# A change to a kernel

A Trainium2 kernel in Tile. Each change is traced through the code before it is run; then its result is given, and at the end why.

## The inputs

From the reference program:

~~~python
kernel_name = 'mk_xattn_ffn_d2_seqx_r8_ca89b7'
~~~

The reference program's inputs, by name, type and shape:

~~~text
x: float32 [64, 128, 128]
fside_BxSxS_0: float32 [64, 128, 128]
ctx_1024: float32 [64, 120, 128]
L0_xattn_Wq: float32 [128, 128]
L0_xattn_bq: float32 [128]
L0_xattn_Wk: float32 [128, 128]
L0_xattn_bk: float32 [128]
L0_xattn_Wv: float32 [128, 128]
L0_xattn_bv: float32 [128]
L0_xattn_Wp: float32 [128, 128]
L0_xattn_bp: float32 [128]
L0_ffn_wqkv: float32 [24, 128]
L0_ffn_w1: float32 [8, 704, 128]
L0_ffn_w2: float32 [8, 128, 352]
L1_xattn_W_q: float32 [128, 128]
L1_xattn_b_q: float32 [128]
L1_xattn_W_k: float32 [128, 128]
L1_xattn_b_k: float32 [128]
L1_xattn_W_v: float32 [128, 128]
L1_xattn_b_v: float32 [128]
L1_xattn_W_o: float32 [128, 128]
L1_xattn_b_o: float32 [128]
L1_ffn_Wg: float32 [8, 128]
L1_ffn_bg: float32 [8]
L1_ffn_W1: float32 [8, 64, 128]
L1_ffn_W2: float32 [8, 128, 64]
~~~

## The kernel

This version passes the check below.

~~~python
from contextlib import ExitStack
import concourse.bass as bass
import concourse.tile as tile
from concourse import mybir
from concourse.masks import make_identity
from concourse._compat import with_exitstack
F32 = mybir.dt.float32
AF = mybir.ActivationFunctionType
ALU = mybir.AluOpType
AX = mybir.AxisListType
PSUM = bass.MemoryType.PSUM
ET = mybir.EngineType
ORDERED = {ET.PE, ET.Activation, ET.DVE}
B = 64
GB = 4
NG = B // GB
S = 128
D = 128
H = 16
HD = 8
NV = 2
NS = 4
KF = 128
KC = 120
E = 8
F = 352
FCH = ((0, 128), (128, 128), (256, 96))
R = 64
EPS = 1e-5
SCALE = HD ** -0.5
BIG = 3.0e38
@with_exitstack
def transformer_kernel(ctx, tc, a, out):
    nc = tc.nc
    const = ctx.enter_context(tc.tile_pool(name="const", bufs=1))
    resid = ctx.enter_context(tc.tile_pool(name="resid", bufs=1))
    xg = []
    for g in range(NG):
        t = resid.tile([S, GB, D], F32, name=f"x_{g}", tag=f"x_{g}")
        xg.append(t)
    def load_x(g):
        nc.sync.dma_start(
            xg[g], a["x"][g * GB : (g + 1) * GB].rearrange("b p d -> p b d")
        )
    for g in range(4):
        load_x(g)
    ident = const.tile([128, 128], F32, name="ident")
    make_identity(nc, ident)
    eps = const.tile([128, 1], F32, name="eps")
    nc.vector.memset(eps, EPS)
    def load_const(name, shape, src):
        t = const.tile(shape, F32, name=f"c_{name}", tag=f"c_{name}")
        nc.sync.dma_start(t, src)
        return t
    def load_row(name, n):
        return load_const(name, [128, n], a[name].partition_broadcast(128))
    def attention_weights(p):
        return dict(
            wq=load_const(p + "wq", [D, NV, 128], a[p + "wq"]),
            wk=load_const(p + "wk", [D, NV, 128], a[p + "wk"]),
            wv=load_const(p + "wv", [D, D], a[p + "wv"]),
            wo=load_const(p + "wo", [D, D], a[p + "wo"]),
            bq=load_const(p + "bq", [128, NS], a[p + "bq"]),
            bk=load_const(p + "bk", [128, NV], a[p + "bk"]),
            bv=load_row(p + "bv", D),
            bo=load_row(p + "bo", D),
        )
    hmask = load_const("hmask", [128, 2], a["hmask"])
    l0 = attention_weights("a0_")
    stat = ctx.enter_context(tc.tile_pool(name="stat", bufs=4))
    rows = ctx.enter_context(tc.tile_pool(name="rows", bufs=2))
    class Norm:
        def __init__(self, n):
            self.mv = const.tile([S, B, 2], F32, name=f"mv_{n}", tag=f"mv_{n}")
            self.rstd = const.tile([S, B], F32, name=f"rstd_{n}", tag=f"rstd_{n}")
            self.n = n
        def stats(self, b):
            st = stat.tile([S, 6], F32, name="st", tag="st")
            nc.vector.bn_stats(st, xg[b // GB][:, b % GB, :])
            nc.vector.bn_aggr(self.mv[:, b, :], st)
        def roots(self, b0, b1):
            sd = stat.tile([S, B], F32, name="sd", tag="sd", bufs=2)
            nc.scalar.activation(
                sd[:, b0:b1], self.mv[:, b0:b1, 1], AF.Sqrt, bias=eps
            )
            nc.vector.reciprocal(self.rstd[:, b0:b1], sd[:, b0:b1])
        def transposed(self, g, pt, dst):
            for j in range(GB):
                b = g * GB + j
                xn = rows.tile([S, D], F32, name="xn", tag="xn", bufs=4)
                nc.vector.tensor_scalar(
                    xn, xg[g][:, j, :], self.mv[:, b, 0:1], self.rstd[:, b : b + 1],
                    ALU.subtract, ALU.mult,
                )
                nc.tensor.transpose(pt[:, j * S : (j + 1) * S], xn, ident)
            nc.scalar.copy(dst, pt)
    norms = [Norm(n) for n in range(4)]
    def attention(layer, w, norm, after, first):
        chunks = [(0, KF), (KF, KC)] if first else [(0, KC)]
        nc_ = len(chunks)
        nk = sum(n for _, n in chunks)
        n0 = chunks[0][1]
        with ExitStack() as es:
            keep = es.enter_context(tc.tile_pool(name=f"keep{layer}", bufs=1))
            work = es.enter_context(tc.tile_pool(name=f"work{layer}", bufs=2))
            ps_a = es.enter_context(tc.tile_pool(name=f"ps_a{layer}", bufs=3, space=PSUM))
            ps_b = es.enter_context(tc.tile_pool(name=f"ps_b{layer}", bufs=3, space=PSUM))
            ps_m = es.enter_context(tc.tile_pool(name=f"ps_m{layer}", bufs=2, space=PSUM))
            k2, vs, nm = [], [], []
            for s in range(2):
                k = keep.tile([128, NV, GB, nk], F32, name=f"k2_{s}", tag=f"k2_{s}")
                k2.append(k)
                cv = []
                for c, (_, n) in enumerate(chunks):
                    v = keep.tile([n, GB, H // 2, 2, 32], F32, name=f"v_{s}_{c}", tag=f"v_{s}_{c}")
                    if c == 0:
                        nc.gpsimd.memset(v, 0.0)
                        for i in range(2):
                            nc.gpsimd.memset(v[:, :, :, i, 16 * i + HD : 16 * i + HD + 1], 1.0)
                    cv.append(v)
                vs.append(cv)
                m = keep.tile([S, NS, 128], F32, name=f"nm_{s}", tag=f"nm_{s}")
                nc.gpsimd.memset(m, 0.0)
                nm.append(m)
            src, q4s, xnTs, ps_, pavs, pts, ots = {}, {}, {}, {}, {}, {}, {}
            def loads(g):
                s = g % 2
                n = KF if first else KC
                t = work.tile([D, GB, n], F32, name="kvT", tag="kvT")
                nc.sync.dma_start(t, a["fsideT" if first else "ctxT"][:, g * GB : (g + 1) * GB, :])
                src[g] = t
                if first:
                    for v in range(NV):
                        nc.sync.dma_start(
                            k2[s][:, v, :, KF:], a["ctx_k"][:, v, g * GB : (g + 1) * GB, :]
                        )
                    nc.sync.dma_start(
                        vs[s][1].rearrange("k b h i w -> k b (h i w)"),
                        a["ctx_v"][:, g * GB : (g + 1) * GB, :],
                    )
            def mtile():
                return ps_m.tile([128, 512], F32, name="ps_m", tag="ps_m")
            def prep_x(g):
                xnT = work.tile([D, GB * S], F32, name="xnT", tag="xnT", bufs=1)
                norm.transposed(g, mtile(), xnT)
                xnTs[g] = xnT
                q4s[g] = work.tile([128, GB, NS, S], F32, name="q4", tag="q4")
            def prep_q(g, v):
                pq = mtile()
                nc.tensor.matmul(pq, lhsT=w["wq"][:, v, :], rhs=xnTs[g], start=True, stop=True)
                for i in range(2):
                    s = 2 * v + i
                    nc.scalar.activation(
                        q4s[g][:, :, s, :], pq.rearrange("p (b q) -> p b q", b=GB),
                        AF.Identity, bias=w["bq"][:, s : s + 1], scale=hmask[:, i : i + 1],
                    )
            def prep_k(g, v):
                pk = mtile()
                nc.tensor.matmul(
                    pk[:, : GB * n0], lhsT=w["wk"][:, v, :],
                    rhs=src[g].rearrange("d b k -> d (b k)"), start=True, stop=True,
                )
                nc.scalar.activation(
                    k2[g % 2][:, v, :, 0:n0], pk[:, : GB * n0].rearrange("p (b k) -> p b k", b=GB),
                    AF.Identity, bias=w["bk"][:, v : v + 1],
                )
            def prep_v(g):
                kvT = src.pop(g)
                pv = mtile()
                for j in range(GB):
                    nc.tensor.matmul(
                        pv[:n0, j * D : (j + 1) * D], lhsT=kvT[:, j, :], rhs=w["wv"],
                        start=True, stop=True,
                    )
                pv5 = pv[:n0, :].rearrange("k (b h i d) -> k b h i d", b=GB, i=2, d=HD)
                bv5 = w["bv"][:n0, :].rearrange("k (h i d) -> k h i d", i=2, d=HD)
                for i in range(2):
                    nc.vector.tensor_tensor(
                        vs[g % 2][0][:, :, :, i, 16 * i : 16 * i + HD], pv5[:, :, :, i, :],
                        bv5[:, :, i, :].unsqueeze(1).to_broadcast([n0, GB, H // 2, HD]),
                        ALU.add,
                    )
                nc.gpsimd.tensor_tensor(
                    xg[g], xg[g], w["bo"].unsqueeze(1).to_broadcast([S, GB, D]), ALU.add
                )
            def prep(g, step):
                if step == 0:
                    prep_x(g)
                    prep_q(g, 0)
                elif step == 1:
                    prep_q(g, 1)
                    prep_k(g, 0)
                elif step == 2:
                    prep_k(g, 1)
                    prep_v(g)
            def max_bank(b, ra, v):
                g, j = divmod(b, GB)
                r = slice(32 * ra, 32 * ra + 32)
                slots = range(2 * v, 2 * v + 2) if first else range(NS)
                pa = ps_a.tile([S, len(slots), nk], F32, name="ps_a", tag="ps_a")
                def mm(u, s):
                    nc.tensor.matmul(
                        pa[:, u, :], lhsT=q4s[g][r, j, s, :], rhs=k2[g % 2][r, s // 2, j, :],
                        start=True, stop=True,
                    )
                half = len(slots) // 2
                parts = [
                    lambda p=p: [mm(u, s) for u, s in enumerate(slots) if u // half == p]
                    for p in range(2)
                ]
                def reduce():
                    nc.vector.tensor_reduce(
                        nm[b % 2][:, slots[0] : slots[-1] + 1, 32 * ra + 16], pa, AX.X, ALU.max,
                        negate=True,
                    )
                return parts, reduce
            def score_bank(b, ra, c):
                g, j = divmod(b, GB)
                k0, n = chunks[c]
                r = slice(32 * ra, 32 * ra + 32)
                pb = ps_b.tile([128, 512], F32, name="ps_b", tag="ps_b")
                def mm(v):
                    nc.tensor.matmul(
                        pb[:n, v * 256 : (v + 1) * 256],
                        lhsT=k2[g % 2][r, v, j, k0 : k0 + n],
                        rhs=q4s[g][r, j, 2 * v : 2 * v + 2, :].rearrange("p s q -> p (s q)"),
                        start=True, stop=True,
                    )
                def exp():
                    nc.scalar.activation(ps_[b][:n, c, ra, :], pb[:n], AF.Exp, scale=SCALE)
                return [lambda: mm(0), lambda: mm(1)], exp
            def round_(ba, bc, rnd):
                one, two = ((0, 2), (1, 3)) if rnd % 2 == 0 else ((1, 3), (0, 2))
                left = [max_bank(ba, ra, rnd // 2) for ra in one] if ba is not None else []
                right = [score_bank(bc, ra, rnd // 2) for ra in two] if bc is not None else []
                banks = [x for pair in zip(left, right) for x in pair] if left and right else left + right
                for u in range(2):
                    for parts, _ in banks:
                        parts[u]()
                for _, after_ in banks:
                    after_()
            def shift(b):
                g, j = divmod(b, GB)
                pm = mtile()
                for s in range(NS):
                    nc.tensor.transpose(pm[:, s * S : (s + 1) * S], nm[b % 2][:, s, :], ident)
                q = q4s[g][:, j, :, :].rearrange("p s q -> p (s q)")
                nc.vector.tensor_tensor(q, q, pm, ALU.add)
            def values(b, v):
                g, j = divmod(b, GB)
                if v == 0:
                    pavs[b] = mtile()
                pav = pavs[b]
                p = ps_[b]
                for i in range(2):
                    for c, (_, n) in enumerate(chunks):
                        for ra in range(4):
                            nc.tensor.matmul(
                                pav[32 * ra : 32 * ra + 32, v * S : (v + 1) * S],
                                lhsT=vs[g % 2][c][:, j, 4 * v + ra, i, :],
                                rhs=p[:n, c, ra, (2 * v + i) * S : (2 * v + i + 1) * S],
                                start=(i == 0 and c == 0), stop=(i == 1 and c == nc_ - 1),
                            )
            def out1(b):
                ov = rows.tile([128, NV * S], F32, name="ov", tag="ov")
                nc.scalar.copy(ov, pavs.pop(b)[:, : NV * S])
                ots[b] = ov
            def out2(b):
                ov = ots.pop(b)
                pt = mtile()
                for v in range(NV):
                    nc.tensor.transpose(pt[:, v * 128 : (v + 1) * 128], ov[:, v * S : (v + 1) * S], ident)
                pt = pt[:, : NV * 128].rearrange("q (h w) -> q h w", w=16)
                rs = stat.tile([S, H], F32, name="rs", tag="rs")
                nc.vector.reciprocal(rs, pt[:, :, HD])
                o = rows.tile([S, H, HD], F32, name="o", tag="o")
                nc.vector.tensor_tensor(
                    o, pt[:, :, 0:HD], rs.unsqueeze(2).to_broadcast([S, H, HD]), ALU.mult
                )
                pts[b] = o
            def out3(b):
                po = ps_m.tile([128, 2, D], F32, name="ps_o", tag="ps_m")
                nc.tensor.transpose(po[:, 0, :], pts[b].rearrange("q h d -> q (h d)"), ident)
                oT = rows.tile([D, S], F32, name="oT", tag="oT")
                nc.scalar.copy(oT, po[:, 0, :])
                pts[b] = po, oT
            def out4(b):
                g, j = divmod(b, GB)
                po, oT = pts.pop(b)
                nc.tensor.matmul(po[:, 1, :], lhsT=oT, rhs=w["wo"], start=True, stop=True)
                xr = xg[g][:, j, :]
                nc.vector.tensor_tensor(xr, xr, po[:, 1, :], ALU.add)
                after.stats(b)
            loads(0)
            yield
            for step in range(3):
                prep(0, step)
            nr = 4 if first else 2
            for it in range(B + 2):
                ba = it if it < B else None
                bc = it - 1 if 0 <= it - 1 < B else None
                bd = it - 2 if it >= 2 else None
                if bc is not None:
                    ps_[bc] = work.tile([128, nc_, 4, 512], F32, name="p", tag="p")
                def outs(k):
                    if bd is not None:
                        (out1, out2, out3, out4)[k](bd)
                if bd is not None:
                    values(bd, 0)
                    values(bd, 1)
                outs(0)
                if it % GB == 1 and it // GB + 1 < NG:
                    loads(it // GB + 1)
                for rnd in range(nr):
                    round_(ba, bc, rnd)
                    if nr == 4:
                        outs(rnd + 1) if rnd < 3 else None
                    else:
                        outs(rnd + 1)
                if ba is not None and it % GB and it // GB + 1 < NG:
                    prep(it // GB + 1, it % GB - 1)
                if nr == 2:
                    outs(3)
                if ba is not None:
                    shift(ba)
                ps_.pop(it - 2, None)
                yield
    def best(lg, n, pool):
        def tl(name, w=E):
            return pool.tile([S, n, w], F32, name=name, tag=name)
        def wide(x):
            return x.to_broadcast([S, n, E])
        order_b = order[:, 0:E].unsqueeze(1).to_broadcast([S, n, E])
        def first_at(l, m, name):
            eq = tl("eq")
            nc.vector.tensor_tensor(eq, l, wide(m), ALU.is_equal)
            nc.vector.tensor_tensor(eq, eq, order_b, ALU.mult)
            at = tl("at", 1)
            nc.vector.tensor_reduce(at, eq, AX.X, ALU.max)
            one = tl(name)
            nc.vector.tensor_tensor(one, order_b, wide(at), ALU.is_equal)
            return one
        m1, m2 = tl("m1", 1), tl("m2", 1)
        nc.vector.tensor_reduce(m1, lg, AX.X, ALU.max)
        one1 = first_at(lg, m1, "one1")
        cap = tl("cap")
        nc.vector.tensor_scalar(cap, one1, -BIG, BIG / 2.0, ALU.mult, ALU.add)
        rest = tl("rest")
        nc.vector.tensor_tensor(rest, lg, cap, ALU.min)
        nc.vector.tensor_reduce(m2, rest, AX.X, ALU.max)
        one2 = first_at(rest, m2, "one2")
        e2 = tl("e2", 1)
        nc.vector.tensor_tensor(e2, m2, m1, ALU.subtract)
        nc.scalar.activation(e2, e2, AF.Exp)
        s1, s2 = tl("s1", 1), tl("s2", 1)
        nc.vector.tensor_scalar(s1, e2, 1.0, None, ALU.add)
        nc.vector.reciprocal(s1, s1)
        nc.vector.tensor_tensor(s2, e2, s1, ALU.mult)
        nc.vector.tensor_tensor(one1, one1, wide(s1), ALU.mult)
        nc.vector.tensor_tensor(one2, one2, wide(s2), ALU.mult)
        return one1, one2
    order = const.tile([128, E], F32, name="order")
    for e in range(E):
        nc.vector.memset(order[:, e : e + 1], float(E - e))
    steps = attention(0, l0, norms[0], norms[1], True)
    next(steps)
    for b in range(4 * GB):
        norms[0].stats(b)
    norms[0].roots(0, 4 * GB)
    next(steps)
    for g in range(4, NG):
        load_x(g)
    l1 = attention_weights("a1_")
    w1 = load_const("w1T", [D, E, 2 * F], a["w1T"])
    w2 = const.tile([128, E, 3, D], F32, name="w2")
    for c, (f0, n) in enumerate(FCH):
        nc.sync.dma_start(
            w2[:n, :, c, :], a["w2T"][:, f0 : f0 + n, :].rearrange("e p d -> p e d")
        )
    wr0 = load_const("wqkvT", [D, 3 * E], a["wqkvT"])
    wr1 = load_const("wgT", [D, E], a["wgT"])
    bg = load_row("bg", E)
    lw1 = load_const("lw1T", [D, E * R], a["lw1T"])
    lw2 = load_const("lw2T", [128, 4, D], a["lw2T"].rearrange("(c p) d -> p c d", p=128))
    for b in range(4 * GB, B):
        norms[0].stats(b)
    norms[0].roots(4 * GB, B)
    with tc.manual_schedule(engines=ORDERED):
        for _ in steps:
            pass
    QT = 16
    gates = const.tile([S, B, E], F32, name="gates")
    def gated(x, g, po, e):
        for j in range(GB):
            b = g * GB + j
            nc.vector.scalar_tensor_tensor(
                x[:, j, :], po[:, j, :], gates[:, b, e : e + 1], x[:, j, :], ALU.mult, ALU.add
            )
    def routed(layer, norm, nlog, wr, xnTs, ps, to_logits):
        norm.roots(0, B)
        lt = []
        with tc.tile_pool(name=f"route{layer}", bufs=2) as rp:
            for q0 in range(0, B, QT):
                lg = rp.tile([S, QT, nlog], F32, name="lg", tag="lg")
                for g in range(q0 // GB, (q0 + QT) // GB):
                    norm.transposed(g, ps.tile([128, 512], F32, name="ps_x", tag="ps_x"), xnTs[g])
                    pl = ps.tile([S, GB, nlog], F32, name="ps_l", tag="ps_l")
                    for j in range(GB):
                        nc.tensor.matmul(
                            pl[:, j, :], lhsT=xnTs[g][:, j * S : (j + 1) * S], rhs=wr,
                            start=True, stop=True,
                        )
                    nc.vector.tensor_copy(lg[:, g * GB - q0 : g * GB - q0 + GB, :], pl)
                one1, one2 = best(to_logits(lg, rp), QT, rp)
                gt = gates[:, q0 : q0 + QT, :]
                nc.vector.tensor_tensor(gt, one1, one2, ALU.add)
    def logits0(mix, rp):
        n = QT
        q = mix[:, :, 0:E].unsqueeze(3).to_broadcast([S, n, E, E])
        k = mix[:, :, E : 2 * E].unsqueeze(2).to_broadcast([S, n, E, E])
        v = mix[:, :, 2 * E : 3 * E].unsqueeze(2).to_broadcast([S, n, E, E])
        p = rp.tile([S, n, E, E], F32, name="pp", tag="pp")
        r1 = rp.tile([S, n, E], F32, name="r1", tag="r1")
        r2 = rp.tile([S, n, E], F32, name="r2", tag="r2")
        nc.vector.tensor_tensor(p, q, k, ALU.mult)
        nc.vector.tensor_reduce(r1, p, AX.X, ALU.max)
        nc.vector.tensor_tensor(p, p, r1.unsqueeze(3).to_broadcast([S, n, E, E]), ALU.subtract)
        nc.scalar.activation(p, p, AF.Exp)
        nc.vector.tensor_reduce(r1, p, AX.X, ALU.add)
        nc.vector.tensor_tensor(p, p, v, ALU.mult)
        nc.vector.tensor_reduce(r2, p, AX.X, ALU.add)
        nc.vector.reciprocal(r1, r1)
        nc.vector.tensor_tensor(r2, r2, r1, ALU.mult)
        return r2
    def logits1(lg, rp):
        nc.vector.tensor_tensor(lg, lg, bg.unsqueeze(1).to_broadcast([S, QT, E]), ALU.add)
        return lg
    def transposed_tiles(pool):
        made = []
        for g in range(NG):
            t = pool.tile([D, GB * S], F32, name=f"xnT_{g}", tag=f"xnT_{g}")
            made.append(t)
        return made
    with ExitStack() as es:
        keep = es.enter_context(tc.tile_pool(name="keepf0", bufs=1))
        work = es.enter_context(tc.tile_pool(name="workf0", bufs=2))
        xnTs = transposed_tiles(keep)
        with tc.tile_pool(name="ps_r0", bufs=2, space=PSUM) as ps:
            routed(0, norms[1], 3 * E, wr0, xnTs, ps, logits0)
        ps_h = es.enter_context(tc.tile_pool(name="ps_h", bufs=3, space=PSUM))
        ps_o = es.enter_context(tc.tile_pool(name="ps_of0", bufs=2, space=PSUM))
        def hidden(g, e):
            hT = work.tile([128, 3, GB * S], F32, name="hT", tag="hT")
            for c, (f0, n) in enumerate(FCH):
                pa = ps_h.tile([128, 512], F32, name="pa", tag="pa")
                nc.tensor.matmul(pa[:n], lhsT=w1[:, e, f0 : f0 + n], rhs=xnTs[g], start=True, stop=True)
                pg = ps_h.tile([128, 512], F32, name="pg", tag="pg")
                nc.tensor.matmul(
                    pg[:n], lhsT=w1[:, e, F + f0 : F + f0 + n], rhs=xnTs[g], start=True, stop=True
                )
                sa = work.tile([128, GB * S], F32, name="sa", tag="sa", bufs=3)
                nc.scalar.activation(sa[:n], pa[:n], AF.Silu)
                nc.vector.tensor_tensor(hT[:n, c, :], sa[:n], pg[:n], ALU.mult)
            return hT
        def project(g, e, hT):
            po = ps_o.tile([S, GB, D], F32, name="po", tag="po")
            for j in range(GB):
                for c, (_, n) in enumerate(FCH):
                    nc.tensor.matmul(
                        po[:, j, :], lhsT=hT[:n, c, j * S : (j + 1) * S], rhs=w2[:n, e, c, :],
                        start=(c == 0), stop=(c == 2),
                    )
            gated(xg[g], g, po, e)
            if e == E - 1:
                for j in range(GB):
                    norms[2].stats(g * GB + j)
        pending = None
        for g in range(NG):
            for e in range(E):
                hT = hidden(g, e)
                if pending is not None:
                    project(*pending)
                pending = (g, e, hT)
        project(*pending)
    steps = attention(1, l1, norms[2], norms[3], False)
    next(steps)
    norms[2].roots(0, B)
    with tc.manual_schedule(engines=ORDERED):
        for _ in steps:
            pass
    with ExitStack() as es:
        keep = es.enter_context(tc.tile_pool(name="keepf1", bufs=1))
        work = es.enter_context(tc.tile_pool(name="workf1", bufs=2))
        xnTs = transposed_tiles(keep)
        with tc.tile_pool(name="ps_r1", bufs=2, space=PSUM) as ps:
            routed(1, norms[3], E, wr1, xnTs, ps, logits1)
        nc.vector.tensor_scalar(gates, gates, 2.0, None, ALU.mult)
        ps_h = es.enter_context(tc.tile_pool(name="ps_h1", bufs=3, space=PSUM))
        ps_o = es.enter_context(tc.tile_pool(name="ps_of1", bufs=4, space=PSUM))
        def lowrank(g):
            hT = work.tile([128, 4, GB * S], F32, name="hT", tag="hT")
            for c in range(4):
                ph = ps_h.tile([128, 512], F32, name="ph", tag="ph")
                nc.tensor.matmul(
                    ph, lhsT=lw1[:, c * 128 : (c + 1) * 128], rhs=xnTs[g], start=True, stop=True
                )
                nc.scalar.activation(hT[:, c, :], ph, AF.Gelu)
            return hT
        def finish(g, hT):
            for e in range(E):
                r = slice(R * (e % 2), R * (e % 2) + R)
                po = ps_o.tile([S, GB, D], F32, name="po", tag="po")
                for j in range(GB):
                    nc.tensor.matmul(
                        po[:, j, :], lhsT=hT[r, e // 2, j * S : (j + 1) * S], rhs=lw2[r, e // 2, :],
                        start=True, stop=True,
                    )
                gated(xg[g], g, po, e)
            nc.sync.dma_start(out[g * GB : (g + 1) * GB].rearrange("b p d -> p b d"), xg[g])
        pending = None
        for g in range(NG):
            hT = lowrank(g)
            if pending is not None:
                finish(*pending)
            pending = (g, hT)
        finish(*pending)
def _laid_out(inp):
    import numpy as np
    A = {k: np.asarray(v) for k, v in inp.items()}
    def padded_w(w):
        p = np.zeros((w.shape[0], NV, 4, 32), np.float32)
        p[..., : 2 * HD] = w.reshape(-1, NV, 4, 2 * HD)
        return p.reshape(-1, NV, 128)
    def slots_b(b):
        p = np.zeros((4, 32, NV, 2), np.float32)
        for i in range(2):
            p[:, i * HD : (i + 1) * HD, :, i] = b.reshape(NV, 4, 2, HD)[:, :, i].transpose(1, 2, 0)
        return p.reshape(128, NS)
    def keys_b(b):
        p = padded_w(b.reshape(1, D)).reshape(NV, 4, 32).copy()
        p[:, :, 2 * HD] = 1.0
        return p.reshape(NV, 128).T
    o = {"x": A["x"]}
    o["fsideT"] = A["fside_BxSxS_0"].transpose(2, 0, 1)
    c = A["ctx_1024"]
    o["ctxT"] = c.transpose(2, 0, 1)
    k = padded_w(c.reshape(B * KC, D)).reshape(B, KC, NV, 4, 32).copy()
    k[..., 2 * HD] = 1.0
    o["ctx_k"] = k.reshape(B, KC, NV, 128).transpose(3, 2, 0, 1)
    v = np.zeros((B, KC, H // 2, 2, 32), np.float32)
    for i in range(2):
        v[:, :, :, i, 16 * i : 16 * i + HD] = c.reshape(B, KC, H // 2, 2, HD)[:, :, :, i]
        v[:, :, :, i, 16 * i + HD] = 1.0
    o["ctx_v"] = v.reshape(B, KC, H * 32).transpose(1, 0, 2)
    m = np.zeros((4, 32, 2), np.float32)
    for i in range(2):
        m[:, i * HD : (i + 1) * HD, i] = 1.0
    o["hmask"] = m.reshape(128, 2)
    for p, l, names, tr in (
        ("a0_", "L0_xattn_", ("Wq", "bq", "Wk", "bk", "Wv", "bv", "Wp", "bp"), False),
        ("a1_", "L1_xattn_", ("W_q", "b_q", "W_k", "b_k", "W_v", "b_v", "W_o", "b_o"), True),
    ):
        wq, bq, wk, bk, wv, bv, wo, bo = (A[l + n] for n in names)
        if tr:
            wq, wk, wv, wo = wq.T, wk.T, wv.T, wo.T
        o[p + "wq"], o[p + "wk"] = padded_w(wq), padded_w(wk)
        o[p + "bq"], o[p + "bk"] = slots_b(bq), keys_b(bk)
        o[p + "wv"], o[p + "bv"] = wv, bv
        o[p + "wo"], o[p + "bo"] = wo, bo
    o["wqkvT"] = A["L0_ffn_wqkv"].T
    o["w1T"] = A["L0_ffn_w1"].transpose(2, 0, 1)
    o["w2T"] = A["L0_ffn_w2"].transpose(0, 2, 1)
    o["wgT"] = A["L1_ffn_Wg"].T
    o["bg"] = A["L1_ffn_bg"]
    o["lw1T"] = A["L1_ffn_W1"].transpose(2, 0, 1).reshape(D, E * R)
    o["lw2T"] = A["L1_ffn_W2"].transpose(0, 2, 1).reshape(E * R, D)
    return {k: np.ascontiguousarray(v) for k, v in o.items()}
def kernel(**inputs):
    import concourse.bacc as _bacc
    from concourse.bass_utils import run_bass_kernel_spmd as _run
    nc = _bacc.Bacc("TRN2", target_bir_lowering=False, num_devices=1)
    arrays, args = {}, {}
    for name, v in _laid_out(inputs).items():
        arrays[f"in_{name}"] = v
        args[name] = nc.dram_tensor(
            f"in_{name}", v.shape, mybir.dt.from_np(v.dtype), kind="ExternalInput"
        ).ap()
    out = nc.dram_tensor("out_x", (B, S, D), F32, kind="ExternalOutput").ap()
    with tile.TileContext(nc) as tc:
        transformer_kernel(tc, args, out)
    r = _run(nc, [arrays], core_ids=[0])
    return r.results[0]["out_x"]
~~~

## The check

Each version is built for the chip and then run in the instruction-level simulator with its race detector on. The run must end, and the outputs must be finite and agree with the reference within bounds. A version can fail by a data race, a semaphore race, a deadlock, NaN or inf, wrong values, a read of memory that it has not written, or a refusal by the build. The simulator fills memory that was never written with NaN and refuses most reads of bytes that still belong to an earlier tile. Tile gives a tile its slot at its first write; tiles of one tag take their slots in the order in which the code first writes them, while other ready work may be reordered; a deadlock over slots is found when the kernel is built.

## Change 1, to the kernel above

~~~diff
--- before.py
+++ after.py
@@ -5,6 +5,7 @@
 from concourse.masks import make_identity
 from concourse._compat import with_exitstack
 F32 = mybir.dt.float32
+I32 = mybir.dt.int32
 AF = mybir.ActivationFunctionType
 ALU = mybir.AluOpType
 AX = mybir.AxisListType
@@ -24,7 +25,10 @@
 KC = 120
 E = 8
 F = 352
-FCH = ((0, 128), (128, 128), (256, 96))
+NF = 3
+TT = 256
+CAP = B * S + TT
+NTL = (2 * B * S + E * (TT - 1)) // TT
 R = 64
 EPS = 1e-5
 SCALE = HD ** -0.5
@@ -84,16 +88,19 @@
                 sd[:, b0:b1], self.mv[:, b0:b1, 1], AF.Sqrt, bias=eps
             )
             nc.vector.reciprocal(self.rstd[:, b0:b1], sd[:, b0:b1])
-        def transposed(self, g, pt, dst):
+        def transposed(self, g, pt, dst, pool=rows, bufs=4):
+            made = []
             for j in range(GB):
                 b = g * GB + j
-                xn = rows.tile([S, D], F32, name="xn", tag="xn", bufs=4)
+                xn = pool.tile([S, D], F32, name="xn", tag="xn", bufs=bufs)
+                made.append(xn)
                 nc.vector.tensor_scalar(
                     xn, xg[g][:, j, :], self.mv[:, b, 0:1], self.rstd[:, b : b + 1],
                     ALU.subtract, ALU.mult,
                 )
                 nc.tensor.transpose(pt[:, j * S : (j + 1) * S], xn, ident)
             nc.scalar.copy(dst, pt)
+            return made
     norms = [Norm(n) for n in range(4)]
     def attention(layer, w, norm, after, first):
         chunks = [(0, KF), (KF, KC)] if first else [(0, KC)]
@@ -356,9 +363,7 @@
         nc.vector.tensor_scalar(s1, e2, 1.0, None, ALU.add)
         nc.vector.reciprocal(s1, s1)
         nc.vector.tensor_tensor(s2, e2, s1, ALU.mult)
-        nc.vector.tensor_tensor(one1, one1, wide(s1), ALU.mult)
-        nc.vector.tensor_tensor(one2, one2, wide(s2), ALU.mult)
-        return one1, one2
+        return one1, one2, s1, s2
     order = const.tile([128, E], F32, name="order")
     for e in range(E):
         nc.vector.memset(order[:, e : e + 1], float(E - e))
@@ -371,16 +376,15 @@
     for g in range(4, NG):
         load_x(g)
     l1 = attention_weights("a1_")
-    w1 = load_const("w1T", [D, E, 2 * F], a["w1T"])
-    w2 = const.tile([128, E, 3, D], F32, name="w2")
-    for c, (f0, n) in enumerate(FCH):
-        nc.sync.dma_start(
-            w2[:n, :, c, :], a["w2T"][:, f0 : f0 + n, :].rearrange("e p d -> p e d")
-        )
     wr0 = load_const("wqkvT", [D, 3 * E], a["wqkvT"])
     wr1 = load_const("wgT", [D, E], a["wgT"])
     bg = load_row("bg", E)
     lw1 = load_const("lw1T", [D, E * R], a["lw1T"])
+    upper = load_const("upper", [128, 128], a["upper"])
+    ones = load_const("ones", [128, 128], a["ones"])
+    steps256 = load_const("steps256", [1, CAP // TT], a["steps256"])
+    tiles = load_const("tiles", [1, NTL], a["tiles"])
+    first_row = load_row("first_row", E)
     lw2 = load_const("lw2T", [128, 4, D], a["lw2T"].rearrange("(c p) d -> p c d", p=128))
     for b in range(4 * GB, B):
         norms[0].stats(b)
@@ -389,31 +393,6 @@
         for _ in steps:
             pass
     QT = 16
-    gates = const.tile([S, B, E], F32, name="gates")
-    def gated(x, g, po, e):
-        for j in range(GB):
-            b = g * GB + j
-            nc.vector.scalar_tensor_tensor(
-                x[:, j, :], po[:, j, :], gates[:, b, e : e + 1], x[:, j, :], ALU.mult, ALU.add
-            )
-    def routed(layer, norm, nlog, wr, xnTs, ps, to_logits):
-        norm.roots(0, B)
-        lt = []
-        with tc.tile_pool(name=f"route{layer}", bufs=2) as rp:
-            for q0 in range(0, B, QT):
-                lg = rp.tile([S, QT, nlog], F32, name="lg", tag="lg")
-                for g in range(q0 // GB, (q0 + QT) // GB):
-                    norm.transposed(g, ps.tile([128, 512], F32, name="ps_x", tag="ps_x"), xnTs[g])
-                    pl = ps.tile([S, GB, nlog], F32, name="ps_l", tag="ps_l")
-                    for j in range(GB):
-                        nc.tensor.matmul(
-                            pl[:, j, :], lhsT=xnTs[g][:, j * S : (j + 1) * S], rhs=wr,
-                            start=True, stop=True,
-                        )
-                    nc.vector.tensor_copy(lg[:, g * GB - q0 : g * GB - q0 + GB, :], pl)
-                one1, one2 = best(to_logits(lg, rp), QT, rp)
-                gt = gates[:, q0 : q0 + QT, :]
-                nc.vector.tensor_tensor(gt, one1, one2, ALU.add)
     def logits0(mix, rp):
         n = QT
         q = mix[:, :, 0:E].unsqueeze(3).to_broadcast([S, n, E, E])
@@ -435,53 +414,197 @@
     def logits1(lg, rp):
         nc.vector.tensor_tensor(lg, lg, bg.unsqueeze(1).to_broadcast([S, QT, E]), ALU.add)
         return lg
-    def transposed_tiles(pool):
-        made = []
-        for g in range(NG):
-            t = pool.tile([D, GB * S], F32, name=f"xnT_{g}", tag=f"xnT_{g}")
-            made.append(t)
-        return made
+    def routed(layer, norm, nlog, wr, ps, to_logits, xnT_of, chosen, pool=rows, bufs=4):
+        norm.roots(0, B)
+        with tc.tile_pool(name=f"route{layer}", bufs=2) as rp:
+            for q0 in range(0, B, QT):
+                lg = rp.tile([S, QT, nlog], F32, name="lg", tag="lg")
+                made = []
+                for g in range(q0 // GB, (q0 + QT) // GB):
+                    xnT = xnT_of(g)
+                    made += norm.transposed(
+                        g, ps.tile([128, 512], F32, name="ps_x", tag="ps_x"), xnT, pool, bufs
+                    )
+                    pl = ps.tile([S, GB, nlog], F32, name="ps_l", tag="ps_l")
+                    for j in range(GB):
+                        nc.tensor.matmul(
+                            pl[:, j, :], lhsT=xnT[:, j * S : (j + 1) * S], rhs=wr,
+                            start=True, stop=True,
+                        )
+                    nc.vector.tensor_copy(lg[:, g * GB - q0 : g * GB - q0 + GB, :], pl)
+                chosen(q0, made, *best(to_logits(lg, rp), QT, rp), rp)
     with ExitStack() as es:
         keep = es.enter_context(tc.tile_pool(name="keepf0", bufs=1))
         work = es.enter_context(tc.tile_pool(name="workf0", bufs=2))
-        xnTs = transposed_tiles(keep)
+        hbm = es.enter_context(tc.tile_pool(name="hbm", bufs=1, space=bass.MemoryType.DRAM))
+        xs = hbm.tile([E * CAP, D], F32, name="xs", tag="xs")
+        ys = hbm.tile([E * CAP, D], F32, name="ys", tag="ys")
+        at = keep.tile([S, B, 2], I32, name="at", tag="at")
+        share = keep.tile([S, B, 2], F32, name="share", tag="share")
+        zero = keep.tile([S, TT], F32, name="zero", tag="zero")
+        nc.vector.memset(zero, 0.0)
+        filled = [first_row]
+        def dispatch(q0, made, one1, one2, s1, s2, rp):
+            m = rp.tile([S, QT, E], F32, name="m", tag="m")
+            nc.vector.tensor_tensor(m, one1, one2, ALU.add)
+            before = ps.tile([S, QT, E], F32, name="before", tag="before", bufs=1)
+            total = ps.tile([S, QT, E], F32, name="total", tag="total", bufs=1)
+            flat = m.rearrange("p q e -> p (q e)")
+            nc.tensor.matmul(before.rearrange("p q e -> p (q e)"), lhsT=upper, rhs=flat, start=True, stop=True)
+            nc.tensor.matmul(total.rearrange("p q e -> p (q e)"), lhsT=ones, rhs=flat, start=True, stop=True)
+            n = rp.tile([S, E, QT], F32, name="n", tag="n")
+            nc.vector.tensor_copy(n, total.rearrange("p q e -> p e q"))
+            sums = rp.tile([S, 1 + E * QT], F32, name="sums", tag="sums")
+            nc.vector.memset(sums[:, 0:1], 0.0)
+            nc.vector.tensor_tensor_scan(
+                sums[:, 1:], n.rearrange("p e q -> p (e q)"), zero[:, : E * QT], 0.0, ALU.add, ALU.add
+            )
+            low = sums[:, : E * QT].rearrange("p (e q) -> p e q", e=E)
+            high = sums[:, 1:].rearrange("p (e q) -> p e q", e=E)
+            start = rp.tile([S, E], F32, name="start", tag="start")
+            nc.vector.tensor_tensor(start, filled[-1], low[:, :, 0], ALU.subtract)
+            after = keep.tile([S, E], F32, name=f"filled_{q0}", tag=f"filled_{q0}")
+            nc.vector.tensor_tensor(after, start, high[:, :, QT - 1], ALU.add)
+            filled.append(after)
+            row = rp.tile([S, E, QT], F32, name="row", tag="row")
+            nc.vector.tensor_tensor(row, low, before.rearrange("p q e -> p e q"), ALU.add)
+            nc.vector.tensor_tensor(row, row, start.unsqueeze(2).to_broadcast([S, E, QT]), ALU.add)
+            for k, one in enumerate((one1, one2)):
+                nc.vector.tensor_tensor(one, one, row.rearrange("p e q -> p q e"), ALU.mult)
+                pos = rp.tile([S, QT], F32, name="pos", tag="pos")
+                nc.vector.tensor_reduce(pos, one, AX.X, ALU.add)
+                nc.vector.tensor_copy(at[:, q0 : q0 + QT, k], pos)
+            nc.vector.tensor_copy(share[:, q0 : q0 + QT, 0:1], s1)
+            nc.vector.tensor_copy(share[:, q0 : q0 + QT, 1:2], s2)
+            for j in range(QT):
+                for k in range(2):
+                    nc.gpsimd.indirect_dma_start(
+                        xs, bass.IndirectOffsetOnAxis(at[:, q0 + j, k : k + 1], 0), made[j], None
+                    )
+        def xnT_of(g):
+            return work.tile([D, GB * S], F32, name="xnT", tag="xnT")
         with tc.tile_pool(name="ps_r0", bufs=2, space=PSUM) as ps:
-            routed(0, norms[1], 3 * E, wr0, xnTs, ps, logits0)
-        ps_h = es.enter_context(tc.tile_pool(name="ps_h", bufs=3, space=PSUM))
+            nc.sync.dma_start(
+                xs[E * CAP - TT :].rearrange("(h p) d -> p h d", p=S),
+                zero.rearrange("p (h d) -> p h d", h=2),
+            )
+            routed(0, norms[1], 3 * E, wr0, ps, logits0, xnT_of, dispatch, keep, 2 * QT)
+        def small(name, shape, dt=F32):
+            return keep.tile(shape, dt, name=name, tag=name)
+        top = filled[-1][0:1, :]
+        count = small("count", [1, E])
+        nc.vector.tensor_tensor(count, top, first_row[0:1, :], ALU.subtract)
+        used = small("used", [1, E, CAP // TT])
+        shape = [1, E, CAP // TT]
+        nc.vector.tensor_tensor(
+            used, count.unsqueeze(2).to_broadcast(shape), steps256.unsqueeze(1).to_broadcast(shape),
+            ALU.is_gt,
+        )
+        nt = small("nt", [1, E])
+        nc.vector.tensor_reduce(nt, used, AX.X, ALU.add)
+        begin = small("begin", [1, 1 + E])
+        nc.vector.memset(begin[:, 0:1], 0.0)
+        nc.vector.tensor_tensor_scan(begin[:, 1:], nt, zero[0:1, :E], 0.0, ALU.add, ALU.add)
+        shape = [1, NTL, E]
+        ge = small("ge", shape)
+        begin_b = begin[:, :E].unsqueeze(1).to_broadcast(shape)
+        nc.vector.tensor_tensor(ge, tiles.unsqueeze(2).to_broadcast(shape), begin_b, ALU.is_ge)
+        te, tb, tr = small("te", [1, NTL]), small("tb", [1, NTL]), small("tr", [1, NTL])
+        nc.vector.tensor_reduce(te, ge, AX.X, ALU.add)
+        nc.vector.tensor_scalar(te, te, 1.0, None, ALU.subtract)
+        nc.vector.tensor_tensor(ge, ge, begin_b, ALU.mult)
+        nc.vector.tensor_reduce(tb, ge, AX.X, ALU.max)
+        nc.vector.tensor_tensor(tr, tiles, tb, ALU.subtract)
+        nc.vector.tensor_scalar(tr, tr, float(TT), float(B * S), ALU.mult, ALU.min)
+        nc.vector.tensor_scalar(tb, te, float(CAP), None, ALU.mult)
+        nc.vector.tensor_tensor(tr, tr, tb, ALU.add)
+        te_i, tr_i, top_i = small("te_i", [1, NTL], I32), small("tr_i", [1, NTL], I32), small("top_i", [1, E], I32)
+        nc.vector.tensor_copy(te_i, te)
+        nc.vector.tensor_copy(tr_i, tr)
+        nc.vector.tensor_copy(top_i, top)
+        def value(ap, most):
+            return nc.values_load(
+                ap, engines=(ET.SP,), min_val=0, max_val=most,
+                skip_runtime_bounds_check_because="it is clamped where it is made",
+            )
+        for e in range(E):
+            r = value(top_i[:, e : e + 1], E * CAP - TT)
+            nc.sync.dma_start(
+                xs[bass.ds(r, TT)].rearrange("(h p) d -> p h d", p=S),
+                zero.rearrange("p (h d) -> p h d", h=2),
+            )
+        ps_x = es.enter_context(tc.tile_pool(name="ps_x0", bufs=2, space=PSUM))
+        ps_h = es.enter_context(tc.tile_pool(name="ps_h", bufs=4, space=PSUM))
         ps_o = es.enter_context(tc.tile_pool(name="ps_of0", bufs=2, space=PSUM))
-        def hidden(g, e):
-            hT = work.tile([128, 3, GB * S], F32, name="hT", tag="hT")
-            for c, (f0, n) in enumerate(FCH):
-                pa = ps_h.tile([128, 512], F32, name="pa", tag="pa")
-                nc.tensor.matmul(pa[:n], lhsT=w1[:, e, f0 : f0 + n], rhs=xnTs[g], start=True, stop=True)
-                pg = ps_h.tile([128, 512], F32, name="pg", tag="pg")
-                nc.tensor.matmul(
-                    pg[:n], lhsT=w1[:, e, F + f0 : F + f0 + n], rhs=xnTs[g], start=True, stop=True
-                )
-                sa = work.tile([128, GB * S], F32, name="sa", tag="sa", bufs=3)
-                nc.scalar.activation(sa[:n], pa[:n], AF.Silu)
-                nc.vector.tensor_tensor(hT[:n, c, :], sa[:n], pg[:n], ALU.mult)
-            return hT
-        def project(g, e, hT):
-            po = ps_o.tile([S, GB, D], F32, name="po", tag="po")
-            for j in range(GB):
-                for c, (_, n) in enumerate(FCH):
+        rows_of, w_of, x_of, xT_of, hT_of = {}, {}, {}, {}, {}
+        def fetch(t):
+            e = value(te_i[:, t : t + 1], E - 1)
+            r = value(tr_i[:, t : t + 1], E * CAP - TT)
+            rows_of[t] = r
+            w = work.tile([128, NF, 3 * 128], F32, name="we", tag="we", bufs=4)
+            nc.sync.dma_start(
+                w.rearrange("p c f -> p (c f)"), a["w12"][bass.ds(e, 1)].rearrange("e p f -> p (e f)")
+            )
+            x = work.tile([S, 2, D], F32, name="xe", tag="xe", bufs=4)
+            nc.sync.dma_start(x, xs[bass.ds(r, TT)].rearrange("(h p) d -> p h d", p=S))
+            w_of[t], x_of[t] = w, x
+        def turn(t):
+            x = x_of.pop(t)
+            pt = ps_x.tile([D, TT], F32, name="pt", tag="pt")
+            for h in range(2):
+                nc.tensor.transpose(pt[:, h * S : (h + 1) * S], x[:, h, :], ident)
+            xT = work.tile([D, TT], F32, name="xT", tag="xT")
+            nc.scalar.copy(xT, pt)
+            xT_of[t] = xT
+        def hidden(t):
+            w, xT = w_of[t], xT_of.pop(t)
+            hT = work.tile([128, NF, TT], F32, name="hT", tag="hT")
+            for c in range(NF):
+                ph = ps_h.tile([128, 2, TT], F32, name="ph", tag="ph")
+                for u in range(2):
                     nc.tensor.matmul(
-                        po[:, j, :], lhsT=hT[:n, c, j * S : (j + 1) * S], rhs=w2[:n, e, c, :],
-                        start=(c == 0), stop=(c == 2),
-                    )
-            gated(xg[g], g, po, e)
-            if e == E - 1:
-                for j in range(GB):
-                    norms[2].stats(g * GB + j)
-        pending = None
-        for g in range(NG):
-            for e in range(E):
-                hT = hidden(g, e)
-                if pending is not None:
-                    project(*pending)
-                pending = (g, e, hT)
-        project(*pending)
+                        ph[:, u, :], lhsT=w[:, c, u * 128 : (u + 1) * 128], rhs=xT, start=True, stop=True
+                    )
+                sa = work.tile([128, TT], F32, name="sa", tag="sa", bufs=3)
+                nc.scalar.activation(sa, ph[:, 0, :], AF.Silu)
+                nc.vector.tensor_tensor(hT[:, c, :], sa, ph[:, 1, :], ALU.mult)
+            hT_of[t] = hT
+        def project(t):
+            w, hT = w_of.pop(t), hT_of.pop(t)
+            po = ps_o.tile([S, 2, D], F32, name="po", tag="po")
+            for h in range(2):
+                for c in range(NF):
+                    nc.tensor.matmul(
+                        po[:, h, :], lhsT=hT[:, c, h * S : (h + 1) * S], rhs=w[:, c, 256:],
+                        start=(c == 0), stop=(c == NF - 1),
+                    )
+            y = work.tile([S, 2, D], F32, name="y", tag="y", bufs=3)
+            nc.vector.tensor_copy(y, po)
+            nc.sync.dma_start(ys[bass.ds(rows_of.pop(t), TT)].rearrange("(h p) d -> p h d", p=S), y)
+        for t in range(3):
+            fetch(t)
+        turn(0)
+        for t in range(NTL):
+            if t + 1 < NTL:
+                turn(t + 1)
+            hidden(t)
+            if t:
+                project(t - 1)
+            if t + 3 < NTL:
+                fetch(t + 3)
+        project(NTL - 1)
+        for b in range(B):
+            y = work.tile([S, 2, D], F32, name="yb", tag="yb", bufs=8)
+            xr = xg[b // GB][:, b % GB, :]
+            for k in range(2):
+                nc.gpsimd.indirect_dma_start(
+                    y[:, k, :], None, ys, bass.IndirectOffsetOnAxis(at[:, b, k : k + 1], 0)
+                )
+            for k in range(2):
+                nc.vector.scalar_tensor_tensor(
+                    xr, y[:, k, :], share[:, b, k : k + 1], xr, ALU.mult, ALU.add
+                )
+            norms[2].stats(b)
     steps = attention(1, l1, norms[2], norms[3], False)
     next(steps)
     norms[2].roots(0, B)
@@ -491,9 +614,24 @@
     with ExitStack() as es:
         keep = es.enter_context(tc.tile_pool(name="keepf1", bufs=1))
         work = es.enter_context(tc.tile_pool(name="workf1", bufs=2))
-        xnTs = transposed_tiles(keep)
+        gates = keep.tile([S, B, E], F32, name="gates", tag="gates")
+        xnTs = []
+        for g in range(NG):
+            t = keep.tile([D, GB * S], F32, name=f"xnT_{g}", tag=f"xnT_{g}")
+            xnTs.append(t)
+        def gated(x, g, po, e):
+            for j in range(GB):
+                b = g * GB + j
+                nc.vector.scalar_tensor_tensor(
+                    x[:, j, :], po[:, j, :], gates[:, b, e : e + 1], x[:, j, :], ALU.mult, ALU.add
+                )
+        def weigh(q0, made, one1, one2, s1, s2, rp):
+            gt = gates[:, q0 : q0 + QT, :]
+            for one, s in ((one1, s1), (one2, s2)):
+                nc.vector.tensor_tensor(one, one, s.to_broadcast([S, QT, E]), ALU.mult)
+            nc.vector.tensor_tensor(gt, one1, one2, ALU.add)
         with tc.tile_pool(name="ps_r1", bufs=2, space=PSUM) as ps:
-            routed(1, norms[3], E, wr1, xnTs, ps, logits1)
+            routed(1, norms[3], E, wr1, ps, logits1, lambda g: xnTs[g], weigh)
         nc.vector.tensor_scalar(gates, gates, 2.0, None, ALU.mult)
         ps_h = es.enter_context(tc.tile_pool(name="ps_h1", bufs=3, space=PSUM))
         ps_o = es.enter_context(tc.tile_pool(name="ps_of1", bufs=4, space=PSUM))
@@ -568,8 +706,20 @@
         o[p + "wv"], o[p + "bv"] = wv, bv
         o[p + "wo"], o[p + "bo"] = wo, bo
     o["wqkvT"] = A["L0_ffn_wqkv"].T
-    o["w1T"] = A["L0_ffn_w1"].transpose(2, 0, 1)
-    o["w2T"] = A["L0_ffn_w2"].transpose(0, 2, 1)
+    w1 = np.zeros((E, D, 2, NF * 128), np.float32)
+    w1[..., :F] = A["L0_ffn_w1"].reshape(E, 2, F, D).transpose(0, 3, 1, 2)
+    w2 = np.zeros((E, NF * 128, D), np.float32)
+    w2[:, :F] = A["L0_ffn_w2"].transpose(0, 2, 1)
+    w12 = np.concatenate(
+        [w1.reshape(E, D, 2, NF, 128).transpose(0, 1, 3, 2, 4).reshape(E, D, NF, 256),
+         w2.reshape(E, NF, 128, D).transpose(0, 2, 1, 3)], axis=3,
+    )
+    o["w12"] = w12.reshape(E, D, NF * 384)
+    o["upper"] = np.triu(np.ones((128, 128), np.float32), 1)
+    o["ones"] = np.ones((128, 128), np.float32)
+    o["steps256"] = np.arange(CAP // TT, dtype=np.float32).reshape(1, -1) * TT
+    o["tiles"] = np.arange(NTL, dtype=np.float32).reshape(1, -1)
+    o["first_row"] = np.arange(E, dtype=np.float32) * CAP
     o["wgT"] = A["L1_ffn_Wg"].T
     o["bg"] = A["L1_ffn_bg"]
     o["lw1T"] = A["L1_ffn_W1"].transpose(2, 0, 1).reshape(D, E * R)
~~~

### Trace

1. Hunks in order.
 - Constants: `TT = 256`, `CAP = 8448`, `NTL = (16384 + 2040) // 256 = 71`.
 - `transposed` gains a pool and a buffer count and returns its tiles.
 - `best` returns `one1, one2, s1, s2` unscaled.
 - `w1`/`w2` leave const; `upper`, `ones`, `steps256`, `tiles` and `first_row` join it.
 - `routed` takes callbacks.
 - Layer 0's feed-forward gets DRAM tiles `xs`, `ys`, a scatter (`dispatch`), per-tile tables, tail fills, 71 dynamic tiles and a gather.
 - Layer 1 keeps dense gating through `weigh`.
 - The host packs `w12` and the tables.

2. Are the ranks right? `upper = triu(ones, 1)` is lhsT, so output row p sums the rows k < p: an exclusive count. `ones` gives the column total on every partition. `sums` holds a running sum over (e, q), with `sums[:, 0:1]` zeroed, so `low` is exclusive and `high` inclusive. For expert e, `start = filled - low[e, 0]`, and `row = low + before + start` gives filled + earlier blocks + earlier rows. `after = start + high[e, 15]` is filled plus this quarter's total. For q0 = 0, `filled` is `first_row` = e * 8448; for q0 = 48 it is the third `after`. Values stay below 67584, under 2^24, so fp32 is exact. Ranks are distinct within an expert, so no scatter index repeats.

3. Operand legality in `dispatch`. `before` and `total` are read by VectorE, one PSUM input per instruction, as the Trainium skill's PSUM page requires. GpSimd touches only SBUF and DRAM. The pointer scalar `share[:, b, k : k + 1]` is a legal [P, 1] operand.

4. PSUM banks. Routing uses `ps_x` 2, `ps_l` 2, `before` 1, `total` 1: six. The expert loop uses 2 + 4 + 2 = 8, each tile at most 2 KiB (`ph` is 2 * 256 * 4 = 2048 bytes). In `po`, the h = 0 chain ends before the h = 1 `start` clears the bank's bits, so no open sum is lost.

5. Space. Const drops 22.5 + 12 KiB; the 32 KiB of `xnTs` leaves layer 0. New: 16 KiB of `xn`, 18 KiB of `we`, and about 40 KiB of others with tables. The old, larger `hT` and `sa` go too, so the total does not grow and no sum is needed.

6. Could slots deadlock? `xn` has 32 slots and each quarter writes 16, held until its scatters. For `we`, with 4 slots: tiles 0, 1, 2 are fetched, then at t = 0 tile 3. At t = 1 `project(0)` precedes `fetch(4)`, which takes the slot of tile 0. At t = 67 `project(66)` precedes `fetch(70)`. `xT` and `hT` each need two slots and have two. The store of y in `project(t-1)` is ahead of `fetch(t+3)` in the code and needs nothing that this fetch brings, so no wait points backward.

7. Weights. `w12` is (E, 128, 3, 384): columns 0:128 and 128:256 are the two halves of a chunk with partition d; 256: is w2 with partition f inside the chunk. Padding from 352 to 384 is zero on both sides, so it adds nothing.

8. Tile tables. `used = count > 256 * i`, so `nt = ceil(count / 256)`. `begin` is an exclusive sum, and only `begin[:, :E]` enters `ge`. `te` is the number of experts with begin <= t, minus 1. `tr = min((t - begin[te]) * 256, 8192) + te * 8448`. The maximum is 67328 = E * CAP - TT, so every access is in bounds.

9. Who writes the rows read by used tiles? The scatters write count rows of each expert. The fill writes `xs[bass.ds(r, TT)]` with r = first_row + count, hence local rows count .. count + 255. The last used tile ends at nt * 256 - 1 <= count + 254. Each used tile is fully written, and the fill never overwrites scattered rows.

10. Who writes the rows read by tiles beyond the used ones? The loop is `for t in range(NTL)` with a fixed 71. The counts sum to 16384, so the used number is 64 plus (sum of padding) / 256, anywhere from 64 to 71; even routing with random residues gives about 68. Suppose 68, with count[7] = 2000: nt[7] = 8 and begin[7] = 60. Tile 67 reads local rows 1792..2047, covered.
 Tile 68 has every begin <= 68, so te = 7, tb = 60, tr = 8 * 256 = 2048: rows 2048..2303. The fill covers 2000..2255, so rows 2256..2303 have no writer. Tile 69 reads 2304..2559 and tile 70 reads 2560..2815, wholly unwritten.

11. Does another line close this? The early fill `xs[E * CAP - TT :]` covers only local rows 8192..8447 of expert 7. The clamp to `float(B * S)` reaches that block only when t - begin[7] >= 32, so at t = 70 begin[7] would have to be at most 38. With moderate routing t - begin[7] is near 8 to 11, and nothing redirects surplus tiles to the zeroed block. No `If` skips them.

12. Consequence. `fetch(68)` DMAs unwritten DRAM, NaN in the simulator, into `xe`; `turn` sends it through TensorE, then Silu and the products follow, and y goes to `ys`. Those rows of `ys` are never gathered, since `at` names only counted rows, so the final output would be unaffected. The failure is the read of unwritten `xs` and NaN on the way. It is avoided only when all 71 tiles are used, or by unusual counts in expert 7 (one surplus tile with count[7] a multiple of 256, for example).

13. Remaining places. The gather reads rows of `ys` below count, all stored by used tiles. DMAs on one queue are not ordered in completion by themselves; the accesses of `xs` and `ys` are to Tile tiles, whose semaphores order the scatter, the fill, the fetch and the gather. Layer 1's `weigh` scales `one1` and `one2` as the removed lines did, and `gates` is written for all four quarters.

14. Weighing. Ranks, tables, slots and banks hold. The open fault is surplus tiles reading rows of expert 7's region that nobody wrote, on every schedule for ordinary routing. The forecast is a failure on that read, with NaN in intermediates as its other face; a pass remains possible if the simulator tolerates unused NaN rows.

Verdict before the run: it reads memory that it has not written, or goes out of bounds (chance of passing: 23 in 100).

### Result

The version produced NaN or inf.

~~~text
NonfiniteError: xs_8918 has 4480 nan elements, 13.671875%
~~~

## Trying a fix

Step 10 found it. In `xs_8918`, 4480 elements at 13.671875% mean 35 rows of a 256-row read, likely the first surplus tile with `count[7]` 35 short of whole tiles. Surplus tiles need written rows; the zeroed block that the `B * S` clamp reaches already supplies them.

~~~diff
--- before.py
+++ after.py
@@ -516,4 +516,8 @@
         nc.vector.tensor_reduce(tb, ge, AX.X, ALU.max)
         nc.vector.tensor_tensor(tr, tiles, tb, ALU.subtract)
+        over = small("over", [1, NTL])
+        nc.vector.tensor_tensor(over, tiles, begin[:, E : E + 1].to_broadcast([1, NTL]), ALU.is_ge)
+        nc.vector.tensor_scalar(over, over, float(B * S // TT), None, ALU.mult)
+        nc.vector.tensor_tensor(tr, tr, over, ALU.add)
         nc.vector.tensor_scalar(tr, tr, float(TT), float(B * S), ALU.mult, ALU.min)
         nc.vector.tensor_scalar(tb, te, float(CAP), None, ALU.mult)
~~~

For t at or past `begin[:, E]`, `te` is 7 and the added 32 forces the clamp, so the row is 67328, the block zeroed before routing. Used tiles keep their rows. `over` costs 284 bytes. Surplus tiles store to the same rows of `ys`, which Tile must order. The main remaining risk is the gather, which has not yet run and names all of the partly written `ys`. A pass is more likely than not. Chance of passing: 77 in 100.

The patched version passed the check.

The run confirms that the patch closes the fault, and the gather from the partly written `ys` passed too; the patch was not run on a chip. This is a cure: each surplus tile now reads the zeroed block, so every fetched row has a writer. It gives up nothing of the change. Surplus tiles still run, and they store to the same 256 rows of `ys`. A tail fill long enough for expert 7's surplus tiles would be another place to mend.

## Why change 1 failed

The check states the rule: memory that was never written holds NaN in the simulator, and a version can fail by reading it; here that read fails even though its result is discarded. Before the change no DRAM tile stood between stages. The loops over g and e ran a fixed amount of work on `xnTs`, which `transposed` had written in full.

By the code, a chip running the failing version would compute on stale bytes and store rows of `ys` that `at` never names, so only the checker objects (not run).

The trace in hindsight. Steps 9 to 12 reached the real cause, and step 10's example, count 2000, decided it: it leaves 48 rows unwritten by the arithmetic that the run's message fits. Step 14 ranked the unwritten read first and NaN as its other face; the run reported NaN.

One number is false. Step 5, "Const drops 22.5 + 12 KiB": `w1` takes 8 * 704 * 4 = 22528 bytes, which is 22 KiB. It does not touch the finding.

The result settles step 14's doubt whether "the simulator tolerates unused NaN rows": it does not. It also shows that not all 71 tiles were used by real rows. Step 10's figure of about 68 used tiles was a guess about the routing, and no run gives the number.

To carry over. When a loop of fixed length covers a number of tiles that depends on the data, follow the addresses of the surplus trips and check that every row of those reads has a writer, even when the results are discarded.
